# A change to a kernel

A Trainium2 kernel in raw Bass. Each change is traced through the code before it is run; then its result is given, and at the end why.

## The inputs

The reference program's inputs, by name, type and shape:

~~~text
r_dense: float32 [512, 128]
ids: int32 [512, 26]
tbl_0: float32 [1250, 128]
tbl_1: float32 [12500, 128]
tbl_2: float32 [125000, 128]
tbl_3: float32 [1000, 128]
tbl_4: float32 [1250, 128]
tbl_5: float32 [12500, 128]
tbl_6: float32 [1250, 128]
tbl_7: float32 [12500, 128]
tbl_8: float32 [1000, 128]
tbl_9: float32 [1000, 128]
tbl_10: float32 [12500, 128]
tbl_11: float32 [1000, 128]
tbl_12: float32 [12500, 128]
tbl_13: float32 [1000, 128]
tbl_14: float32 [1250, 128]
tbl_15: float32 [1250, 128]
tbl_16: float32 [1250, 128]
tbl_17: float32 [12500, 128]
tbl_18: float32 [1000, 128]
tbl_19: float32 [1250, 128]
tbl_20: float32 [12500, 128]
tbl_21: float32 [1250, 128]
tbl_22: float32 [1250, 128]
tbl_23: float32 [1250, 128]
tbl_24: float32 [12500, 128]
tbl_25: float32 [1250, 128]
W_top1: float32 [479, 512]
b_top1: float32 [512]
W_top2: float32 [512, 256]
b_top2: float32 [256]
W_top3: float32 [256, 1]
~~~

## The kernel

This version passes the check below.

~~~python
import numpy as np
import concourse.bass as bass
from concourse import mybir
from contextlib import ExitStack
P = 128
B = 512
D = 128
TILES = B // P
ROWS = [1250, 12500, 125000, 1000, 1250, 12500, 1250, 12500, 1000, 1000, 12500, 1000, 12500,
        1000, 1250, 1250, 1250, 12500, 1000, 1250, 12500, 1250, 1250, 1250, 12500, 1250]
TABLES = len(ROWS)
FEATURES = TABLES + 1
HIDDEN1, HIDDEN2 = 512, 256
N1 = HIDDEN1 // P
SELECT_PARTS = 125
SELECTED_COUNT = 8
SELECTED = sorted((f for f in range(TABLES) if ROWS[f] <= 1250), key=lambda f: ROWS[f])[:SELECTED_COUNT]
GATHERED = [f for f in range(TABLES) if f not in SELECTED]
PLACES = [ROWS[f] // SELECT_PARTS for f in SELECTED]
MAX_PLACES = max(PLACES)
CHUNK0 = [sum(PLACES[:k]) for k in range(SELECTED_COUNT + 1)]
ROW0_AT = {n: at for at, n in enumerate(sorted(set(PLACES)))}
GROUP = 4
GROUPS = -(-len(GATHERED) // GROUP)
SLOTS = 32
SLOT_FEATURE = [f + 1 for f in GATHERED] + [f + 1 for f in SELECTED] + [0]
DENSE_SLOT = FEATURES - 1
SELECT_SLOT0 = len(GATHERED)
MOVING = FEATURES - 1
FOUR = P // SLOTS
PRODUCT_COLS = FOUR * MOVING
PRODUCTS_PER_BANK = 4
BATCH_BANKS = 2
BATCH_PRODUCTS = BATCH_BANKS * PRODUCTS_PER_BANK
BATCHES = P // (BATCH_PRODUCTS * FOUR)
HALF = SLOTS // 2
WIDE = MOVING - HALF + 1
NARROW = HALF - 1
TAIL_COLUMNS = HALF - WIDE
BIAS_AT = WIDE * SLOTS
PACKED = 3 * P
assert BIAS_AT < PACKED and TAIL_COLUMNS * (TAIL_COLUMNS + 1) // 2 <= HALF
def packed_at(j):
    if j >= HALF:
        return SLOTS * (j - HALF)
    if j > TAIL_COLUMNS:
        w = HALF - j
        return SLOTS * w + HALF + w
    return HALF + j * (j - 1) // 2
PAIR_CHUNKS = PACKED // P
DENSE_CHUNK = PAIR_CHUNKS
CHUNKS1 = PAIR_CHUNKS + 1
WARM_UP_PRODUCTS = 14
ONEHOTS = 12
IDS_BUFFERS = 3
PART_BUFFERS = 3
AHEAD = 2
RAW_BUFFERS = 3
WEIGHT_LOADS = 3
WEIGHT_COLS = CHUNKS1 * HIDDEN1 // 2
LOADS = SELECTED_COUNT + WEIGHT_LOADS
def raw_landed_at(n):
    return sum(32 if m < SELECTED_COUNT else 16 for m in range(n % RAW_BUFFERS, n + 1, RAW_BUFFERS))
def schedule():
    groups = iter(range(GROUPS * TILES))
    def rows():
        yield "rows", next(groups)
    mlp = lambda t: ([("dense", t), ("pairsT", t)], [("layer1", t)], [("hiddenT", t)], [("layer2", t)])
    yield "warm_up", 0
    for k in range(SELECTED_COUNT):
        if k == 1:
            yield "dense_high", 0
        if k == SELECTED_COUNT // 2:
            yield "dense_low", 0
        yield "select", k
        yield from rows()
    for n in range(BATCHES):
        yield "products", n
        if n < WEIGHT_LOADS:
            yield "weights_in", n
        if n < 2 * GROUPS - SELECTED_COUNT:
            yield from rows()
    yield "pack", 0
    for t in range(1, TILES):
        for n, step in enumerate(mlp(t - 1)):
            yield "products", BATCHES * t + n
            if n == BATCHES - 1:
                yield "pack", t
            if t + 1 < TILES:
                yield from rows()
            yield from step
            if t + 1 < TILES and BATCHES - 1 > n >= 2 * BATCHES - 1 - GROUPS:
                yield from rows()
    for step in mlp(TILES - 1):
        yield from step
SCHEDULE = list(schedule())
def build(nc, idx, ids_by_table, dense_t, tables, w1, w2, b2, w3, out):
    fp32, fp32r, i32 = mybir.dt.float32, mybir.dt.float32r, mybir.dt.int32
    ALU, ACT = mybir.AluOpType, mybir.ActivationFunctionType
    with ExitStack() as ctx:
        def sb(name, shape, dt=fp32):
            return ctx.enter_context(nc.sbuf_tensor(name, shape, dt))
        def sem(name):
            return ctx.enter_context(nc.semaphore(name))
        idx_sb = sb("idx_sb", [P, TILES, TABLES], i32)
        ids_all = sb("ids_all", [P, IDS_BUFFERS, B], i32)
        ids_rel = sb("ids_rel", [P, IDS_BUFFERS, B])
        minus_row0 = sb("minus_row0", [P, len(ROW0_AT)])
        partition = sb("partition", [P, 1])
        identity = sb("identity", [P, P])
        raw = sb("raw", [P, RAW_BUFFERS, MAX_PLACES * D])
        table_h = sb("table_h", [P, PART_BUFFERS, MAX_PLACES, D], fp32r)
        table_l = sb("table_l", [P, PART_BUFFERS, MAX_PLACES, D], fp32r)
        onehot = sb("onehot", [P, ONEHOTS, B], fp32r)
        rows = sb("rows", [P, 2, len(GATHERED), D])
        featT = sb("featT", [P, TILES, P // FOUR, FOUR, SLOTS])
        denseT = sb("denseT", [P, B])
        dense_h = sb("dense_h", [P, B], fp32r)
        dense_l = sb("dense_l", [P, B], fp32r)
        diag = sb("diag", [P, 2, MOVING, SLOTS])
        narrow = sb("narrow", [P, NARROW, SLOTS])
        packed = sb("packed", [P, 2, PACKED])
        pairs_h = sb("pairs_h", [P, PAIR_CHUNKS, P], fp32r)
        pairs_l = sb("pairs_l", [P, PAIR_CHUNKS, P], fp32r)
        w1_h, w1_l = onehot[:, 0:CHUNKS1, :], onehot[:, CHUNKS1:2 * CHUNKS1, :]
        w2_h, w2_l = (onehot[:, at:at + N1 // 2, :].rearrange("p c (u n) -> p (c u) n", n=HIDDEN2)
                      for at in (2 * CHUNKS1, 2 * CHUNKS1 + N1 // 2))
        b2_all = sb("b2_all", [P, HIDDEN2])
        w3_all = sb("w3_all", [P, HIDDEN2])
        h1 = sb("h1", [P, N1, P])
        h1T_h = sb("h1T_h", [P, N1, P], fp32r)
        h1T_l = sb("h1T_l", [P, N1, P], fp32r)
        h2 = sb("h2", [P, HIDDEN2])
        h2_w3 = sb("h2_w3", [P, HIDDEN2])
        y = sb("y", [P, TILES])
        sums = ctx.enter_context(nc.psum_tensor("sums", [P, 2, 512], fp32))
        rowsT = ctx.enter_context(nc.psum_tensor("rowsT", [P, GROUP, P], fp32))
        mlpT = ctx.enter_context(nc.psum_tensor("mlpT", [P, N1, P], fp32))
        gram = ctx.enter_context(nc.psum_tensor("gram", [P, 2 * BATCH_BANKS, 512], fp32))
        idx_landed = sem("idx_landed")
        ids_landed = [sem(f"ids_landed{k}") for k in range(IDS_BUFFERS)]
        raw_landed = [sem(f"raw_landed{k}") for k in range(RAW_BUFFERS)]
        dense_landed = sem("dense_landed")
        b2_landed = sem("b2_landed")
        w3_landed = sem("w3_landed")
        rows_landed = [sem(f"rows_landed{s}") for s in range(len(GATHERED))]
        identity_zeroed = sem("identity_zeroed")
        identity_ready = sem("identity_ready")
        partition_ready = sem("partition_ready")
        row0_ready = sem("row0_ready")
        ids_rel_done = sem("ids_rel_done")
        padding_set = sem("padding_set")
        packed_set = sem("packed_set")
        load_high = sem("load_high")
        load_low = sem("load_low")
        dense_copied = sem("dense_copied")
        dense_high = sem("dense_high")
        dense_low = sem("dense_low")
        onehot_built = sem("onehot_built")
        chunk_selected = sem("chunk_selected")
        selected_copied = sem("selected_copied")
        rows_turned = sem("rows_turned")
        rows_copied = sem("rows_copied")
        products_done = sem("products_done")
        diag_by_dve = sem("diag_by_dve")
        diag_by_act = sem("diag_by_act")
        wide_turned = sem("wide_turned")
        narrow_turned = sem("narrow_turned")
        packed_by_dve = sem("packed_by_dve")
        packed_by_act = sem("packed_by_act")
        pairs_turned = sem("pairs_turned")
        pairs_high = sem("pairs_high")
        pairs_low = sem("pairs_low")
        h1_summed = sem("h1_summed")
        h1_done = sem("h1_done")
        h1_turned = sem("h1_turned")
        h1_high = sem("h1_high")
        h1_low = sem("h1_low")
        h2_summed = sem("h2_summed")
        h2_biased = sem("h2_biased")
        y_done = sem("y_done")
        stored = [sem(f"stored{t}") for t in range(TILES)]
        def slot_view(slot):
            return featT[:, :, :, :, slot].rearrange("p t g b -> p t b g")
        def by_sample(x):
            return x.rearrange("p (t b g) -> p t b g", t=TILES, b=FOUR)
        def group_slots(m):
            return range(GROUP * (m % GROUPS), min(GROUP * (m % GROUPS) + GROUP, len(GATHERED)))
        def high_low(n):
            if n < SELECTED_COUNT:
                cols = PLACES[n] * D
                return [x[0:SELECT_PARTS, n % PART_BUFFERS, 0:PLACES[n], :].rearrange("p r d -> p (r d)")
                        for x in (table_h, table_l)] + [SELECT_PARTS, cols]
            n -= SELECTED_COUNT
            if n < 2:
                half = CHUNKS1 // 2
                return [x[:, half * n:half * (n + 1), :].rearrange("p c n -> p (c n)")
                        for x in (w1_h, w1_l)] + [P, WEIGHT_COLS]
            return [x.rearrange("p c n -> p (c n)") for x in (w2_h, w2_l)] + [P, N1 * HIDDEN2]
        def table_parts(n):
            cols = PLACES[n] * D
            src = tables[SELECTED[n]].rearrange("(p r) d -> p (r d)", r=PLACES[n])
            return [(raw[lo:hi, n % RAW_BUFFERS, 0:cols], src[lo:hi]) for lo, hi in ((0, 112), (112, SELECT_PARTS))]
        block = ctx.enter_context(nc.Block())
        @block.sync
        def _(sp):
            sp.dma_start(idx_sb[:], idx.rearrange("p (t f) -> p t f", t=TILES)).then_inc(idx_landed, 16)
            for n in range(LOADS):
                buf = n % RAW_BUFFERS
                if n == 0:
                    continue
                if n < SELECTED_COUNT:
                    if n >= IDS_BUFFERS:
                        sp.wait_ge(ids_rel_done, n - IDS_BUFFERS + 1)
                    sp.dma_start(ids_all[:, n % IDS_BUFFERS, :], ids_by_table[n:n + 1, :].broadcast_to([P, B])
                                 ).then_inc(ids_landed[n % IDS_BUFFERS], 16)
                if n >= RAW_BUFFERS:
                    sp.wait_ge(load_low, n - RAW_BUFFERS + 1)
                if n < SELECTED_COUNT:
                    for dst, src in table_parts(n):
                        sp.dma_start(dst, src).then_inc(raw_landed[buf], 16)
                elif n < SELECTED_COUNT + 2:
                    half = n - SELECTED_COUNT
                    sp.dma_start(raw[:, buf, 0:WEIGHT_COLS], w1[:, WEIGHT_COLS * half:WEIGHT_COLS * (half + 1)]
                                 ).then_inc(raw_landed[buf], 16)
                else:
                    sp.dma_start(raw[:, buf, 0:N1 * HIDDEN2], w2).then_inc(raw_landed[buf], 16)
                if n == 1:
                    sp.dma_start(denseT[:], dense_t).then_inc(dense_landed, 16)
            sp.dma_start(b2_all[:], b2.broadcast_to([P, HIDDEN2])).then_inc(b2_landed, 16)
            sp.dma_start(w3_all[:], w3.broadcast_to([P, HIDDEN2])).then_inc(w3_landed, 16)
            out_by_tile = out.rearrange("(t p) o -> t p o", p=P)
            for t in range(TILES):
                sp.wait_ge(y_done, t + 1)
                sp.dma_start(out_by_tile[t], y[:, t:t + 1]).then_inc(stored[t], 16)
            for t in range(TILES):
                sp.wait_ge(stored[t], 16)
        @block.gpsimd
        def _(pool):
            nc.gpsimd.iota(partition[:], pattern=[[1, 1]], base=0, channel_multiplier=1,
                           allow_small_or_imprecise_dtypes=True).then_inc(partition_ready, 1)
            nc.gpsimd.memset(identity[:], 0.0).then_inc(identity_zeroed, 1)
            pool.wait_ge(identity_zeroed, 1)
            nc.gpsimd.affine_select(out=identity[:], in_=identity[:], compare_op=ALU.not_equal, fill=1.0, base=0,
                                    pattern=[[-1, P]], channel_multiplier=1).then_inc(identity_ready, 1)
            pool.wait_ge(idx_landed, 16)
            for t in range(TILES):
                for s, f in enumerate(GATHERED):
                    if t >= 1:
                        pool.wait_ge(rows_landed[s], 16 * t)
                    if t >= 2:
                        pool.wait_ge(rows_turned, GROUPS * (t - 2) + s // GROUP + 1)
                    pool.indirect_dma_start(
                        rows[:, t % 2, s, :], None, tables[f],
                        bass.IndirectOffsetOnAxis(ap=idx_sb[:, t, f:f + 1], axis=0)).then_inc(rows_landed[s], 16)
        def copy_diagonal(copy, n, samples):
            t, batch, half = n // BATCHES, n % BATCHES, n % 2
            for b in samples:
                src = gram[SLOTS * b:SLOTS * (b + 1), BATCH_BANKS * half:BATCH_BANKS * (half + 1),
                           0:PRODUCTS_PER_BANK * PRODUCT_COLS]
                src = src.rearrange("p k (g b j) -> p j k g b", g=PRODUCTS_PER_BANK, b=FOUR)[:, :, :, :, b]
                dst = diag[SLOTS * b:SLOTS * (b + 1), t % 2, :, BATCH_PRODUCTS * batch:BATCH_PRODUCTS * (batch + 1)]
                last = copy(dst.rearrange("p j (k g) -> p j k g", k=BATCH_BANKS), src)
            return last
        def pack_narrow(copy, t, columns):
            for j in columns:
                last = copy(packed[:, t % 2, packed_at(j):packed_at(j) + j], narrow[:, j - 1, 0:j])
            return last
        @block.scalar
        def _(act):
            def load_in(n):
                high, _, parts, cols = high_low(n)
                act.wait_ge(raw_landed[n % RAW_BUFFERS], raw_landed_at(n))
                if PART_BUFFERS <= n < SELECTED_COUNT:
                    act.wait_ge(chunk_selected, CHUNK0[n - PART_BUFFERS + 1])
                elif n >= SELECTED_COUNT:
                    act.wait_ge(chunk_selected, CHUNK0[SELECTED_COUNT])
                nc.scalar.copy(high, raw[0:parts, n % RAW_BUFFERS, 0:cols]).then_inc(load_high, 1)
            def ids_in(k):
                buf, at = k % IDS_BUFFERS, ROW0_AT[PLACES[k]]
                act.wait_ge(ids_landed[buf], 16 * (k // IDS_BUFFERS + 1))
                if k >= IDS_BUFFERS:
                    act.wait_ge(onehot_built, CHUNK0[k - IDS_BUFFERS + 1])
                nc.scalar.activation(ids_rel[0:SELECT_PARTS, buf, :], ids_all[0:SELECT_PARTS, buf, :], ACT.Identity,
                                     bias=minus_row0[0:SELECT_PARTS, at:at + 1]).then_inc(ids_rel_done, 1)
            act.dma_start(ids_all[:, 0, :], ids_by_table[0:1, :].broadcast_to([P, B])).then_inc(ids_landed[0], 16)
            for dst, src in table_parts(0):
                act.dma_start(dst, src).then_inc(raw_landed[0], 16)
            act.wait_ge(partition_ready, 1)
            for places, at in ROW0_AT.items():
                nc.scalar.activation(minus_row0[:, at:at + 1], partition[:], ACT.Identity,
                                     scale=-float(places)).then_inc(row0_ready, 1)
            act.wait_ge(row0_ready, len(ROW0_AT))
            for k in range(AHEAD):
                ids_in(k)
                load_in(k)
            for step, n in SCHEDULE:
                if step == "select":
                    if n + AHEAD < SELECTED_COUNT:
                        ids_in(n + AHEAD)
                        load_in(n + AHEAD)
                    act.wait_ge(chunk_selected, CHUNK0[n + 1])
                    nc.scalar.copy(slot_view(SELECT_SLOT0 + n), by_sample(sums[:, n % 2, :])
                                   ).then_inc(selected_copied, 1)
                elif step == "dense_high":
                    act.wait_ge(dense_landed, 16)
                    nc.scalar.copy(dense_h[:], denseT[:]).then_inc(dense_high, 1)
                elif step == "weights_in":
                    load_in(SELECTED_COUNT + n)
                elif step == "rows":
                    slots = group_slots(n)
                    act.wait_ge(rows_turned, n + 1)
                    dst = featT[:, n // GROUPS, :, :, slots[0]:slots[-1] + 1]
                    nc.scalar.copy(dst.rearrange("p g b f -> p f b g"),
                                   rowsT[:, 0:len(slots), :].rearrange("p f (b g) -> p f b g", b=FOUR)
                                   ).then_inc(rows_copied, 1)
                elif step == "products":
                    act.wait_ge(products_done, n + 1)
                    if n // BATCHES >= 2:
                        act.wait_ge(narrow_turned, n // BATCHES - 1)
                    copy_diagonal(nc.scalar.copy, n, (2, 3)).then_inc(diag_by_act, 1)
                elif step == "pack":
                    act.wait_ge(narrow_turned, n + 1)
                    act.wait_ge(wide_turned, n + 1)
                    pack_narrow(nc.scalar.copy, n, range(1, HALF, 2)).then_inc(packed_by_act, 1)
                elif step == "pairsT":
                    act.wait_ge(pairs_turned, n + 1)
                    if n >= 1:
                        act.wait_ge(h1_summed, n)
                    nc.scalar.copy(pairs_h[:], mlpT[:, 0:PAIR_CHUNKS, :]).then_inc(pairs_high, 1)
                elif step == "layer1":
                    act.wait_ge(h1_summed, n + 1)
                    if n >= 1:
                        act.wait_ge(h1_turned, n)
                    nc.scalar.activation(h1[:].rearrange("p c b -> p (c b)"), sums[:, 0, :],
                                         ACT.Relu).then_inc(h1_done, 1)
                elif step == "hiddenT":
                    act.wait_ge(h1_turned, n + 1)
                    if n >= 1:
                        act.wait_ge(h2_summed, n)
                    nc.scalar.copy(h1T_h[:], mlpT[:]).then_inc(h1_high, 1)
        @block.vector
        def _(dve):
            def load_in(n):
                high, low, parts, cols = high_low(n)
                dve.wait_ge(load_high, n + 1)
                if PART_BUFFERS <= n < SELECTED_COUNT:
                    dve.wait_ge(chunk_selected, CHUNK0[n - PART_BUFFERS + 1])
                elif n >= SELECTED_COUNT:
                    dve.wait_ge(chunk_selected, CHUNK0[SELECTED_COUNT])
                nc.vector.tensor_tensor(low, raw[0:parts, n % RAW_BUFFERS, 0:cols], high.bitcast(fp32),
                                        ALU.subtract).then_inc(load_low, 1)
            def build_onehots(k, places):
                for c in places:
                    n = CHUNK0[k] + c
                    if n >= ONEHOTS:
                        dve.wait_ge(chunk_selected, n - ONEHOTS + 1)
                    nc.vector.tensor_scalar(onehot[0:SELECT_PARTS, n % ONEHOTS, :],
                                            ids_rel[0:SELECT_PARTS, k % IDS_BUFFERS, :], float(c), None,
                                            ALU.is_equal).then_inc(onehot_built, 1)
            nc.vector.memset(packed[:, :, BIAS_AT:], 0.0).then_inc(packed_set, 1)
            dve.wait_ge(packed_set, 1)
            nc.vector.memset(packed[:, :, BIAS_AT:BIAS_AT + 1], 1.0).then_inc(packed_set, 1)
            nc.vector.memset(featT[:].rearrange("p t g b s -> p (t g b) s")[:, :, FEATURES:SLOTS], 0.0).then_inc(padding_set, 1)
            for step, n in SCHEDULE:
                if step == "select":
                    dve.wait_ge(ids_rel_done, n + 1)
                    middle = PLACES[n] // 2
                    if n == 0:
                        build_onehots(0, range(middle))
                        load_in(0)
                    else:
                        build_onehots(n, range(middle))
                    if n + 1 < SELECTED_COUNT:
                        load_in(n + 1)
                    build_onehots(n, range(middle, PLACES[n]))
                elif step == "dense_low":
                    dve.wait_ge(dense_high, 1)
                    nc.vector.tensor_copy(slot_view(DENSE_SLOT), by_sample(denseT[:])).then_inc(dense_copied, 1)
                    nc.vector.tensor_tensor(dense_l[:], denseT[:], dense_h[:].bitcast(fp32),
                                            ALU.subtract).then_inc(dense_low, 1)
                elif step == "weights_in":
                    load_in(SELECTED_COUNT + n)
                elif step == "products":
                    dve.wait_ge(products_done, n + 1)
                    if n // BATCHES >= 2:
                        dve.wait_ge(narrow_turned, n // BATCHES - 1)
                    copy_diagonal(nc.vector.tensor_copy, n, (0, 1)).then_inc(diag_by_dve, 1)
                elif step == "pack":
                    dve.wait_ge(diag_by_dve, BATCHES * (n + 1))
                    dve.wait_ge(diag_by_act, BATCHES * (n + 1))
                    if n >= 2:
                        dve.wait_ge(pairs_turned, n - 1)
                    nc.vector.transpose(packed[:, n % 2, 0:BIAS_AT],
                                        diag[:, n % 2, HALF - 1:, :].rearrange("p j g -> p (j g)")
                                        ).then_inc(wide_turned, 1)
                    if n >= 1:
                        dve.wait_ge(packed_by_act, n)
                        dve.wait_ge(packed_by_dve, n)
                    nc.vector.transpose(narrow[:].rearrange("p j i -> p (j i)"),
                                        diag[:, n % 2, 0:HALF - 1, :].rearrange("p j g -> p (j g)")
                                        ).then_inc(narrow_turned, 1)
                    dve.wait_ge(wide_turned, n + 1)
                    dve.wait_ge(narrow_turned, n + 1)
                    pack_narrow(nc.vector.tensor_copy, n, range(2, HALF, 2)).then_inc(packed_by_dve, 1)
                elif step == "pairsT":
                    dve.wait_ge(pairs_high, n + 1)
                    if n >= 1:
                        dve.wait_ge(h1_summed, n)
                    nc.vector.tensor_tensor(pairs_l[:], mlpT[:, 0:PAIR_CHUNKS, :], pairs_h[:].bitcast(fp32),
                                            ALU.subtract).then_inc(pairs_low, 1)
                elif step == "hiddenT":
                    dve.wait_ge(h1_high, n + 1)
                    if n >= 1:
                        dve.wait_ge(h2_summed, n)
                    nc.vector.tensor_tensor(h1T_l[:], mlpT[:], h1T_h[:].bitcast(fp32),
                                            ALU.subtract).then_inc(h1_low, 1)
                elif step == "layer2":
                    if n == 0:
                        dve.wait_ge(b2_landed, 16)
                        dve.wait_ge(w3_landed, 16)
                    else:
                        dve.wait_ge(y_done, n)
                    dve.wait_ge(h2_summed, n + 1)
                    nc.vector.tensor_tensor(h2[:], sums[:, 1, 0:HIDDEN2], b2_all[:], ALU.add).then_inc(h2_biased, 1)
                    dve.wait_ge(h2_biased, n + 1)
                    nc.vector.scalar_tensor_tensor(h2_w3[:], h2[:], 0.0, w3_all[:], ALU.max, ALU.mult,
                                                   accum_out=y[:, n:n + 1]).then_inc(y_done, 1)
        @block.tensor
        def _(pe):
            def passes(dst, chunks, left_h, left_l, right_h, right_l, low_ready, first=True, last=True):
                for c in chunks:
                    nc.tensor.matmul(dst, left_h[:, c, :], right_h[:, c, :], start=first and c == chunks[0], stop=False)
                    nc.tensor.matmul(dst, left_h[:, c, :], right_l[:, c, :], start=False, stop=False)
                pe.wait_ge(*low_ready)
                for c in chunks:
                    end = nc.tensor.matmul(dst, left_l[:, c, :], right_h[:, c, :], start=False,
                                           stop=last and c == chunks[-1])
                return end
            for step, n in SCHEDULE:
                if step == "warm_up":
                    pe.wait_ge(identity_ready, 1)
                    for _ in range(WARM_UP_PRODUCTS):
                        nc.tensor.matmul(gram[:, 0, 0:P], identity[:], identity[:], start=True, stop=True)
                elif step == "select":
                    pe.wait_ge(load_low, n + 1)
                    if n >= 2:
                        pe.wait_ge(selected_copied, n - 1)
                    for c in range(PLACES[n]):
                        m = CHUNK0[n] + c
                        pe.wait_ge(onehot_built, m + 1)
                        hot = onehot[0:SELECT_PARTS, m % ONEHOTS, :]
                        nc.tensor.matmul(sums[:, n % 2, :], table_h[0:SELECT_PARTS, n % PART_BUFFERS, c, :], hot,
                                         start=(c == 0), stop=False)
                        nc.tensor.matmul(sums[:, n % 2, :], table_l[0:SELECT_PARTS, n % PART_BUFFERS, c, :], hot,
                                         start=False, stop=(c == PLACES[n] - 1)).then_inc(chunk_selected, 1)
                elif step == "rows":
                    t = n // GROUPS
                    if n == 0:
                        pe.wait_ge(identity_ready, 1)
                    else:
                        pe.wait_ge(rows_copied, n)
                    for i, s in enumerate(group_slots(n)):
                        pe.wait_ge(rows_landed[s], 16 * (t + 1))
                        last = nc.tensor.transpose(rowsT[:, i, :], rows[:, t % 2, s, :], identity[:])
                    last.then_inc(rows_turned, 1)
                elif step == "products":
                    t, batch = divmod(n, BATCHES)
                    if n == 0:
                        pe.wait_ge(selected_copied, SELECTED_COUNT)
                        pe.wait_ge(dense_copied, 1)
                        pe.wait_ge(padding_set, 1)
                    if batch == 0:
                        pe.wait_ge(rows_copied, GROUPS * (t + 1))
                    if n >= 2:
                        pe.wait_ge(diag_by_dve, n - 1)
                        pe.wait_ge(diag_by_act, n - 1)
                    for m in range(BATCH_PRODUCTS):
                        four = featT[:, t, BATCH_PRODUCTS * batch + m]
                        col = PRODUCT_COLS * (m % PRODUCTS_PER_BANK)
                        dst = gram[:, BATCH_BANKS * (n % 2) + m // PRODUCTS_PER_BANK, col:col + PRODUCT_COLS]
                        last = nc.tensor.matmul(dst, four.rearrange("p b s -> p (b s)"), four[:, :, 1:FEATURES], start=True, stop=True)
                    last.then_inc(products_done, 1)
                elif step == "dense":
                    if n == 0:
                        pe.wait_ge(dense_low, 1)
                        pe.wait_ge(load_low, SELECTED_COUNT + 2)
                    else:
                        pe.wait_ge(h1_done, n)
                    w = [x[:, DENSE_CHUNK, :] for x in (w1_h, w1_l)]
                    d = [x[:, P * n:P * (n + 1)] for x in (dense_h, dense_l)]
                    for part, (left, right) in enumerate(((d[0], w[0]), (d[0], w[1]), (d[1], w[0]))):
                        nc.tensor.matmul(sums[:, 0, :], left, right, start=(part == 0), stop=False)
                elif step == "pairsT":
                    pe.wait_ge(packed_by_dve, n + 1)
                    pe.wait_ge(packed_by_act, n + 1)
                    if n == 0:
                        pe.wait_ge(packed_set, 2)
                    else:
                        pe.wait_ge(h1_low, n)
                    for c in range(PAIR_CHUNKS):
                        last = nc.tensor.transpose(mlpT[:, c, :], packed[:, n % 2, P * c:P * (c + 1)], identity[:])
                    last.then_inc(pairs_turned, 1)
                elif step == "layer1":
                    pe.wait_ge(pairs_high, n + 1)
                    passes(sums[:, 0, :], range(PAIR_CHUNKS), pairs_h, pairs_l, w1_h, w1_l,
                           low_ready=(pairs_low, n + 1), first=False).then_inc(h1_summed, 1)
                elif step == "hiddenT":
                    pe.wait_ge(h1_done, n + 1)
                    for c in range(N1):
                        last = nc.tensor.transpose(mlpT[:, c, :], h1[:, c, :], identity[:])
                    last.then_inc(h1_turned, 1)
                elif step == "layer2":
                    if n == 0:
                        pe.wait_ge(load_low, LOADS)
                    else:
                        pe.wait_ge(h2_biased, n)
                    pe.wait_ge(h1_high, n + 1)
                    passes(sums[:, 1, 0:HIDDEN2], range(N1), h1T_h, h1T_l, w2_h, w2_l,
                           low_ready=(h1_low, n + 1)).then_inc(h2_summed, 1)
def pair_row(a, b):
    return a * (FEATURES - 1) - a * (a - 1) // 2 + (b - a - 1)
def arrange_w1(w, b):
    arranged = np.zeros((CHUNKS1 * P, HIDDEN1), w.dtype)
    for j in range(1, FEATURES):
        for i in range(j):
            arranged[packed_at(j) + i] = w[pair_row(*sorted((SLOT_FEATURE[i], SLOT_FEATURE[j])))]
    arranged[BIAS_AT] = b
    arranged[DENSE_CHUNK * P:] = w[FEATURES * (FEATURES - 1) // 2:]
    return arranged.reshape(CHUNKS1, P, HIDDEN1).transpose(1, 0, 2).reshape(P, CHUNKS1 * HIDDEN1)
def kernel(**inputs):
    import concourse.bacc as bacc
    from concourse.bass_utils import run_bass_kernel_spmd
    ids, dense = np.asarray(inputs["ids"]), np.asarray(inputs["r_dense"])
    w2 = np.asarray(inputs["W_top2"])
    host = {
        "idx": ids.reshape(TILES, P, TABLES).transpose(1, 0, 2).reshape(P, TILES * TABLES),
        "ids_by_table": ids.T[SELECTED],
        "dense_t": dense.T,
        **{f"tbl_{f}": np.asarray(inputs[f"tbl_{f}"]) for f in range(TABLES)},
        "w1": arrange_w1(np.asarray(inputs["W_top1"]), np.asarray(inputs["b_top1"])),
        "w2": w2.reshape(N1, P, HIDDEN2).transpose(1, 0, 2).reshape(P, N1 * HIDDEN2),
        "b2": np.asarray(inputs["b_top2"]).reshape(1, HIDDEN2),
        "w3": np.asarray(inputs["W_top3"]).reshape(1, HIDDEN2),
    }
    host = {name: np.ascontiguousarray(a) for name, a in host.items()}
    nc = bacc.Bacc("TRN2", target_bir_lowering=False, num_devices=1)
    aps = {name: nc.dram_tensor(name, a.shape, mybir.dt.from_np(a.dtype), kind="ExternalInput").ap()
           for name, a in host.items()}
    out = nc.dram_tensor("y_out", (B, 1), mybir.dt.float32, kind="ExternalOutput").ap()
    build(nc, aps["idx"], aps["ids_by_table"], aps["dense_t"], [aps[f"tbl_{f}"] for f in range(TABLES)],
          aps["w1"], aps["w2"], aps["b2"], aps["w3"], out)
    return run_bass_kernel_spmd(nc, [host], core_ids=[0]).results[0]["y_out"]
~~~

## The check

Each version is built for the chip and then run in the instruction-level simulator with its race detector on. The run must end, and the outputs must be finite and agree with the reference within bounds. A version can fail by a data race, a semaphore race, a deadlock, NaN or inf, wrong values, a read of memory that it has not written, or a refusal by the build. The simulator fills memory that was never written with NaN and refuses most reads of bytes that still belong to an earlier tile.

## Change 1, to the kernel above

~~~diff
--- before.py
+++ after.py
@@ -50,7 +50,7 @@
 PAIR_CHUNKS = PACKED // P
 DENSE_CHUNK = PAIR_CHUNKS
 CHUNKS1 = PAIR_CHUNKS + 1
-WARM_UP_PRODUCTS = 14
+WARM_UP_PRODUCTS = 16
 ONEHOTS = 12
 IDS_BUFFERS = 3
 PART_BUFFERS = 3
@@ -59,6 +59,14 @@
 WEIGHT_LOADS = 3
 WEIGHT_COLS = CHUNKS1 * HIDDEN1 // 2
 LOADS = SELECTED_COUNT + WEIGHT_LOADS
+FIRST_PIECES = 2
+PIECES = 2
+PIECE_CHUNKS = 2
+HALF_HIDDEN1 = HIDDEN1 // 2
+def piece(p, chunks):
+    return range(PIECE_CHUNKS * p, min(PIECE_CHUNKS * (p + 1), chunks))
+def split_at(n):
+    return n + FIRST_PIECES
 def raw_landed_at(n):
     return sum(32 if m < SELECTED_COUNT else 16 for m in range(n % RAW_BUFFERS, n + 1, RAW_BUFFERS))
 def schedule():
@@ -76,18 +84,19 @@
         yield from rows()
     for n in range(BATCHES):
         yield "products", n
-        if n < WEIGHT_LOADS:
+        if n < 2:
             yield "weights_in", n
         if n < 2 * GROUPS - SELECTED_COUNT:
             yield from rows()
     yield "pack", 0
+    yield "weights_in", 2
     for t in range(1, TILES):
         for n, step in enumerate(mlp(t - 1)):
             yield "products", BATCHES * t + n
+            if t + 1 < TILES:
+                yield from rows()
             if n == BATCHES - 1:
                 yield "pack", t
-            if t + 1 < TILES:
-                yield from rows()
             yield from step
             if t + 1 < TILES and BATCHES - 1 > n >= 2 * BATCHES - 1 - GROUPS:
                 yield from rows()
@@ -127,7 +136,7 @@
                       for at in (2 * CHUNKS1, 2 * CHUNKS1 + N1 // 2))
         b2_all = sb("b2_all", [P, HIDDEN2])
         w3_all = sb("w3_all", [P, HIDDEN2])
-        h1 = sb("h1", [P, N1, P])
+        h1 = sb("h1", [P, HIDDEN1])
         h1T_h = sb("h1T_h", [P, N1, P], fp32r)
         h1T_l = sb("h1T_l", [P, N1, P], fp32r)
         h2 = sb("h2", [P, HIDDEN2])
@@ -172,7 +181,8 @@
         pairs_high = sem("pairs_high")
         pairs_low = sem("pairs_low")
         h1_summed = sem("h1_summed")
-        h1_done = sem("h1_done")
+        h1_by_act = sem("h1_by_act")
+        h1_by_dve = sem("h1_by_dve")
         h1_turned = sem("h1_turned")
         h1_high = sem("h1_high")
         h1_low = sem("h1_low")
@@ -197,6 +207,9 @@
                 return [x[:, half * n:half * (n + 1), :].rearrange("p c n -> p (c n)")
                         for x in (w1_h, w1_l)] + [P, WEIGHT_COLS]
             return [x.rearrange("p c n -> p (c n)") for x in (w2_h, w2_l)] + [P, N1 * HIDDEN2]
+        def column_pieces(n, cols):
+            step = cols // FIRST_PIECES if n == 0 else cols
+            return [slice(at, at + step) for at in range(0, cols, step)]
         def table_parts(n):
             cols = PLACES[n] * D
             src = tables[SELECTED[n]].rearrange("(p r) d -> p (r d)", r=PLACES[n])
@@ -207,15 +220,15 @@
             sp.dma_start(idx_sb[:], idx.rearrange("p (t f) -> p t f", t=TILES)).then_inc(idx_landed, 16)
             for n in range(LOADS):
                 buf = n % RAW_BUFFERS
-                if n == 0:
-                    continue
                 if n < SELECTED_COUNT:
                     if n >= IDS_BUFFERS:
                         sp.wait_ge(ids_rel_done, n - IDS_BUFFERS + 1)
                     sp.dma_start(ids_all[:, n % IDS_BUFFERS, :], ids_by_table[n:n + 1, :].broadcast_to([P, B])
                                  ).then_inc(ids_landed[n % IDS_BUFFERS], 16)
+                if n == 0:
+                    continue
                 if n >= RAW_BUFFERS:
-                    sp.wait_ge(load_low, n - RAW_BUFFERS + 1)
+                    sp.wait_ge(load_low, split_at(n - RAW_BUFFERS))
                 if n < SELECTED_COUNT:
                     for dst, src in table_parts(n):
                         sp.dma_start(dst, src).then_inc(raw_landed[buf], 16)
@@ -275,7 +288,9 @@
                     act.wait_ge(chunk_selected, CHUNK0[n - PART_BUFFERS + 1])
                 elif n >= SELECTED_COUNT:
                     act.wait_ge(chunk_selected, CHUNK0[SELECTED_COUNT])
-                nc.scalar.copy(high, raw[0:parts, n % RAW_BUFFERS, 0:cols]).then_inc(load_high, 1)
+                for piece_cols in column_pieces(n, cols):
+                    nc.scalar.copy(high[:, piece_cols], raw[0:parts, n % RAW_BUFFERS, piece_cols]
+                                   ).then_inc(load_high, 1)
             def ids_in(k):
                 buf, at = k % IDS_BUFFERS, ROW0_AT[PLACES[k]]
                 act.wait_ge(ids_landed[buf], 16 * (k // IDS_BUFFERS + 1))
@@ -283,7 +298,6 @@
                     act.wait_ge(onehot_built, CHUNK0[k - IDS_BUFFERS + 1])
                 nc.scalar.activation(ids_rel[0:SELECT_PARTS, buf, :], ids_all[0:SELECT_PARTS, buf, :], ACT.Identity,
                                      bias=minus_row0[0:SELECT_PARTS, at:at + 1]).then_inc(ids_rel_done, 1)
-            act.dma_start(ids_all[:, 0, :], ids_by_table[0:1, :].broadcast_to([P, B])).then_inc(ids_landed[0], 16)
             for dst, src in table_parts(0):
                 act.dma_start(dst, src).then_inc(raw_landed[0], 16)
             act.wait_ge(partition_ready, 1)
@@ -322,34 +336,42 @@
                 elif step == "pack":
                     act.wait_ge(narrow_turned, n + 1)
                     act.wait_ge(wide_turned, n + 1)
-                    pack_narrow(nc.scalar.copy, n, range(1, HALF, 2)).then_inc(packed_by_act, 1)
+                    pack_narrow(nc.scalar.copy, n, range(2, HALF, 2)).then_inc(packed_by_act, 1)
                 elif step == "pairsT":
-                    act.wait_ge(pairs_turned, n + 1)
                     if n >= 1:
                         act.wait_ge(h1_summed, n)
-                    nc.scalar.copy(pairs_h[:], mlpT[:, 0:PAIR_CHUNKS, :]).then_inc(pairs_high, 1)
+                    for p in range(PIECES):
+                        cs = piece(p, PAIR_CHUNKS)
+                        act.wait_ge(pairs_turned, PIECES * n + p + 1)
+                        nc.scalar.copy(pairs_h[:, cs[0]:cs[-1] + 1, :], mlpT[:, cs[0]:cs[-1] + 1, :]
+                                       ).then_inc(pairs_high, 1)
                 elif step == "layer1":
                     act.wait_ge(h1_summed, n + 1)
                     if n >= 1:
-                        act.wait_ge(h1_turned, n)
-                    nc.scalar.activation(h1[:].rearrange("p c b -> p (c b)"), sums[:, 0, :],
-                                         ACT.Relu).then_inc(h1_done, 1)
+                        act.wait_ge(h1_turned, PIECES * n)
+                    nc.scalar.activation(h1[:, 0:HALF_HIDDEN1], sums[:, 0, 0:HALF_HIDDEN1],
+                                         ACT.Relu).then_inc(h1_by_act, 1)
                 elif step == "hiddenT":
-                    act.wait_ge(h1_turned, n + 1)
                     if n >= 1:
                         act.wait_ge(h2_summed, n)
-                    nc.scalar.copy(h1T_h[:], mlpT[:]).then_inc(h1_high, 1)
+                    for p in range(PIECES):
+                        cs = piece(p, N1)
+                        act.wait_ge(h1_turned, PIECES * n + p + 1)
+                        nc.scalar.copy(h1T_h[:, cs[0]:cs[-1] + 1, :], mlpT[:, cs[0]:cs[-1] + 1, :]
+                                       ).then_inc(h1_high, 1)
         @block.vector
         def _(dve):
             def load_in(n):
                 high, low, parts, cols = high_low(n)
-                dve.wait_ge(load_high, n + 1)
                 if PART_BUFFERS <= n < SELECTED_COUNT:
                     dve.wait_ge(chunk_selected, CHUNK0[n - PART_BUFFERS + 1])
                 elif n >= SELECTED_COUNT:
                     dve.wait_ge(chunk_selected, CHUNK0[SELECTED_COUNT])
-                nc.vector.tensor_tensor(low, raw[0:parts, n % RAW_BUFFERS, 0:cols], high.bitcast(fp32),
-                                        ALU.subtract).then_inc(load_low, 1)
+                pieces = column_pieces(n, cols)
+                for at, piece_cols in enumerate(pieces):
+                    dve.wait_ge(load_high, split_at(n) - len(pieces) + at + 1)
+                    nc.vector.tensor_tensor(low[:, piece_cols], raw[0:parts, n % RAW_BUFFERS, piece_cols],
+                                            high[:, piece_cols].bitcast(fp32), ALU.subtract).then_inc(load_low, 1)
             def build_onehots(k, places):
                 for c in places:
                     n = CHUNK0[k] + c
@@ -390,7 +412,7 @@
                     dve.wait_ge(diag_by_dve, BATCHES * (n + 1))
                     dve.wait_ge(diag_by_act, BATCHES * (n + 1))
                     if n >= 2:
-                        dve.wait_ge(pairs_turned, n - 1)
+                        dve.wait_ge(pairs_turned, PIECES * (n - 1))
                     nc.vector.transpose(packed[:, n % 2, 0:BIAS_AT],
                                         diag[:, n % 2, HALF - 1:, :].rearrange("p j g -> p (j g)")
                                         ).then_inc(wide_turned, 1)
@@ -402,19 +424,31 @@
                                         ).then_inc(narrow_turned, 1)
                     dve.wait_ge(wide_turned, n + 1)
                     dve.wait_ge(narrow_turned, n + 1)
-                    pack_narrow(nc.vector.tensor_copy, n, range(2, HALF, 2)).then_inc(packed_by_dve, 1)
+                    pack_narrow(nc.vector.tensor_copy, n, range(1, HALF, 2)).then_inc(packed_by_dve, 1)
                 elif step == "pairsT":
-                    dve.wait_ge(pairs_high, n + 1)
                     if n >= 1:
                         dve.wait_ge(h1_summed, n)
-                    nc.vector.tensor_tensor(pairs_l[:], mlpT[:, 0:PAIR_CHUNKS, :], pairs_h[:].bitcast(fp32),
-                                            ALU.subtract).then_inc(pairs_low, 1)
+                    for p in range(PIECES):
+                        cs = piece(p, PAIR_CHUNKS)
+                        dve.wait_ge(pairs_high, PIECES * n + p + 1)
+                        nc.vector.tensor_tensor(pairs_l[:, cs[0]:cs[-1] + 1, :], mlpT[:, cs[0]:cs[-1] + 1, :],
+                                                pairs_h[:, cs[0]:cs[-1] + 1, :].bitcast(fp32),
+                                                ALU.subtract).then_inc(pairs_low, 1)
+                elif step == "layer1":
+                    dve.wait_ge(h1_summed, n + 1)
+                    if n >= 1:
+                        dve.wait_ge(h1_turned, PIECES * n)
+                    nc.vector.tensor_scalar(h1[:, HALF_HIDDEN1:], sums[:, 0, HALF_HIDDEN1:], 0.0, None,
+                                            ALU.max).then_inc(h1_by_dve, 1)
                 elif step == "hiddenT":
-                    dve.wait_ge(h1_high, n + 1)
                     if n >= 1:
                         dve.wait_ge(h2_summed, n)
-                    nc.vector.tensor_tensor(h1T_l[:], mlpT[:], h1T_h[:].bitcast(fp32),
-                                            ALU.subtract).then_inc(h1_low, 1)
+                    for p in range(PIECES):
+                        cs = piece(p, N1)
+                        dve.wait_ge(h1_high, PIECES * n + p + 1)
+                        nc.vector.tensor_tensor(h1T_l[:, cs[0]:cs[-1] + 1, :], mlpT[:, cs[0]:cs[-1] + 1, :],
+                                                h1T_h[:, cs[0]:cs[-1] + 1, :].bitcast(fp32),
+                                                ALU.subtract).then_inc(h1_low, 1)
                 elif step == "layer2":
                     if n == 0:
                         dve.wait_ge(b2_landed, 16)
@@ -428,14 +462,17 @@
                                                    accum_out=y[:, n:n + 1]).then_inc(y_done, 1)
         @block.tensor
         def _(pe):
-            def passes(dst, chunks, left_h, left_l, right_h, right_l, low_ready, first=True, last=True):
-                for c in chunks:
-                    nc.tensor.matmul(dst, left_h[:, c, :], right_h[:, c, :], start=first and c == chunks[0], stop=False)
-                    nc.tensor.matmul(dst, left_h[:, c, :], right_l[:, c, :], start=False, stop=False)
-                pe.wait_ge(*low_ready)
-                for c in chunks:
-                    end = nc.tensor.matmul(dst, left_l[:, c, :], right_h[:, c, :], start=False,
-                                           stop=last and c == chunks[-1])
+            def passes(dst, tile, chunks, left_h, left_l, right_h, right_l, high_ready, low_ready, first=True):
+                for p in range(PIECES):
+                    pe.wait_ge(high_ready, PIECES * tile + p + 1)
+                    for c in piece(p, chunks):
+                        nc.tensor.matmul(dst, left_h[:, c, :], right_h[:, c, :], start=first and c == 0, stop=False)
+                        nc.tensor.matmul(dst, left_h[:, c, :], right_l[:, c, :], start=False, stop=False)
+                for p in range(PIECES):
+                    pe.wait_ge(low_ready, PIECES * tile + p + 1)
+                    for c in piece(p, chunks):
+                        end = nc.tensor.matmul(dst, left_l[:, c, :], right_h[:, c, :], start=False,
+                                               stop=(c == chunks - 1))
                 return end
             for step, n in SCHEDULE:
                 if step == "warm_up":
@@ -443,11 +480,14 @@
                     for _ in range(WARM_UP_PRODUCTS):
                         nc.tensor.matmul(gram[:, 0, 0:P], identity[:], identity[:], start=True, stop=True)
                 elif step == "select":
-                    pe.wait_ge(load_low, n + 1)
+                    if n >= 1:
+                        pe.wait_ge(load_low, split_at(n))
                     if n >= 2:
                         pe.wait_ge(selected_copied, n - 1)
                     for c in range(PLACES[n]):
                         m = CHUNK0[n] + c
+                        if n == 0 and c % (PLACES[0] // FIRST_PIECES) == 0:
+                            pe.wait_ge(load_low, c // (PLACES[0] // FIRST_PIECES) + 1)
                         pe.wait_ge(onehot_built, m + 1)
                         hot = onehot[0:SELECT_PARTS, m % ONEHOTS, :]
                         nc.tensor.matmul(sums[:, n % 2, :], table_h[0:SELECT_PARTS, n % PART_BUFFERS, c, :], hot,
@@ -484,9 +524,10 @@
                 elif step == "dense":
                     if n == 0:
                         pe.wait_ge(dense_low, 1)
-                        pe.wait_ge(load_low, SELECTED_COUNT + 2)
+                        pe.wait_ge(load_low, split_at(SELECTED_COUNT + 1))
                     else:
-                        pe.wait_ge(h1_done, n)
+                        pe.wait_ge(h1_by_act, n)
+                        pe.wait_ge(h1_by_dve, n)
                     w = [x[:, DENSE_CHUNK, :] for x in (w1_h, w1_l)]
                     d = [x[:, P * n:P * (n + 1)] for x in (dense_h, dense_l)]
                     for part, (left, right) in enumerate(((d[0], w[0]), (d[0], w[1]), (d[1], w[0]))):
@@ -497,27 +538,26 @@
                     if n == 0:
                         pe.wait_ge(packed_set, 2)
                     else:
-                        pe.wait_ge(h1_low, n)
-                    for c in range(PAIR_CHUNKS):
-                        last = nc.tensor.transpose(mlpT[:, c, :], packed[:, n % 2, P * c:P * (c + 1)], identity[:])
-                    last.then_inc(pairs_turned, 1)
+                        pe.wait_ge(h1_low, PIECES * n)
+                    for p in range(PIECES):
+                        for c in piece(p, PAIR_CHUNKS):
+                            last = nc.tensor.transpose(mlpT[:, c, :], packed[:, n % 2, P * c:P * (c + 1)], identity[:])
+                        last.then_inc(pairs_turned, 1)
                 elif step == "layer1":
-                    pe.wait_ge(pairs_high, n + 1)
-                    passes(sums[:, 0, :], range(PAIR_CHUNKS), pairs_h, pairs_l, w1_h, w1_l,
-                           low_ready=(pairs_low, n + 1), first=False).then_inc(h1_summed, 1)
+                    passes(sums[:, 0, :], n, PAIR_CHUNKS, pairs_h, pairs_l, w1_h, w1_l, pairs_high, pairs_low,
+                           first=False).then_inc(h1_summed, 1)
                 elif step == "hiddenT":
-                    pe.wait_ge(h1_done, n + 1)
-                    for c in range(N1):
-                        last = nc.tensor.transpose(mlpT[:, c, :], h1[:, c, :], identity[:])
-                    last.then_inc(h1_turned, 1)
+                    for p, half_done in enumerate((h1_by_act, h1_by_dve)):
+                        pe.wait_ge(half_done, n + 1)
+                        for c in piece(p, N1):
+                            last = nc.tensor.transpose(mlpT[:, c, :], h1[:, P * c:P * (c + 1)], identity[:])
+                        last.then_inc(h1_turned, 1)
                 elif step == "layer2":
                     if n == 0:
-                        pe.wait_ge(load_low, LOADS)
+                        pe.wait_ge(load_low, split_at(LOADS - 1))
                     else:
                         pe.wait_ge(h2_biased, n)
-                    pe.wait_ge(h1_high, n + 1)
-                    passes(sums[:, 1, 0:HIDDEN2], range(N1), h1T_h, h1T_l, w2_h, w2_l,
-                           low_ready=(h1_low, n + 1)).then_inc(h2_summed, 1)
+                    passes(sums[:, 1, 0:HIDDEN2], n, N1, h1T_h, h1T_l, w2_h, w2_l, h1_high, h1_low).then_inc(h2_summed, 1)
 def pair_row(a, b):
     return a * (FEATURES - 1) - a * (a - 1) // 2 + (b - a - 1)
 def arrange_w1(w, b):
~~~

### Trace

1. The diff in order. Warm-up products go from 14 to 16 on gram bank 0. New helpers `piece` and `split_at` appear. `weights_in` 2 moves behind `pack` 0, and `rows` moves in front of `pack`. `h1` becomes [P, 512]. `h1_done` splits into `h1_by_act` and `h1_by_dve`. Load 0 gets two column pieces, so `load_high` and `load_low` count differently. The ids DMA for table 0 moves from the scalar queue to SP. The odd and even narrow columns swap owners. `pairsT` and `hiddenT` run in two pieces through `mlpT`, `pairs_h/l` and `h1T_h/l`. `layer1` is shared by ScalarE and VectorE on `sums` bank 0. `passes` takes the semaphores per piece, and the PE waits are rescaled.

2. Constants. There are 8 selected tables and 18 gathered ones, so GROUPS = 5. BATCHES = 128/(8·4) = 4, CHUNKS1 = 4, N1 = 4, LOADS = 11. `PLACES[0]` = 8. For pairs, `piece(0,3)` = 0,1 and `piece(1,3)` = 2. For hidden, the pieces are 0,1 and 2,3.

3. Do the load counts fit? Load 0 increments twice, each later load once, so load n is complete at n + 2 = `split_at(n)`. VectorE waits on `load_high` at `split_at(n) - len(pieces) + at + 1`: 1 and 2 for n = 0, 3 for n = 1, 12 for n = 10. SP at n = 3 waits `load_low` >= 2, and at n = 10 it waits for 9, which is load 7, the previous user of raw buffer 1. PE layer2 waits for 12. All agree.

4. Does select 0 read the right half? cols = 1024, pieces are 0:512 and 512:1024, and chunk c = 4 begins at column 512. PE waits `load_low` 1 at c = 0 and 2 at c = 4. VectorE builds onehots 0 to 3, then load 0, then load 1, then onehots 4 to 7. Load 1 needs `load_high` 3, which ScalarE reaches before the schedule loop since AHEAD = 2. No cycle forms.

5. ids for table 0: SP issues it to `ids_all` buffer 0 with `ids_landed[0]` += 16, and the scalar issue is removed, so 16·(k//3+1) still counts once per use. Reuse at n = 3 waits `ids_rel_done` >= 1. `raw_landed[0]` still receives 32 from the scalar queue before SP's load 3, which waits for `load_low` 2.

6. Does the schedule still produce 20 row groups? Select gives 8, products of tile 0 give 2, and tiles 1 and 2 give 4 + 1 each. PE runs products, rows, step; ScalarE runs products, rows, pack. ScalarE's `rows_turned` wait depends only on PE and the gathers, whose waits concern tile t-2. VectorE's pack needs `diag_by_act`, incremented before ScalarE's rows. ScalarE's pack then waits on VectorE. No loop. Load 10 after pack 0 writes onehot slots 8 to 11, gated by `CHUNK0[8]`, and is finished before PE's layer2 at tile 0.

7. Is the swapped packing sound? ScalarE takes j = 2,4,…,14 and VectorE 1,3,…,15; together every column 1 to 15 once. Both engines wait for wide and narrow turns. VectorE's overwrite of `narrow` waits for both pack counts. Reuse of `packed` at n = 2 waits `pairs_turned` >= 2, both pieces of tile 0. These close.

8. Buffer reuse in `h1`: both halves wait `h1_turned` >= 2n, and PE transposes chunks 0,1 after `h1_by_act` and 2,3 after `h1_by_dve`, matching columns 0:256 and 256:512. Dense of tile n waits for both counts before its start matmul on `sums` bank 0. The new `tensor_scalar` with max has one PSUM input and an SBUF fp32 output, which is legal. `pairs_h` reuse waits `h1_summed` n, and `h1T_h` reuse waits `h2_summed` n.

9. The PSUM banks in `pairsT`. `mlpT` is [P, 4, 128] fp32, 4·128·4 = 2048 bytes, exactly one bank. PE transposes chunks 0 and 1, increments `pairs_turned` to 1, and proceeds straight to chunk 2 with no wait. ScalarE, released by `act.wait_ge(pairs_turned, PIECES * n + p + 1)` at 1, reads chunks 0:2 over all 128 partitions. Does anything order the write of chunk 2 against this read? PE has no wait between the pieces, and ScalarE's wait for 2 stands only before its second copy. Nothing does. The bytes are disjoint, but bank and quadrants are the same. The Trainium skill's PSUM page states that two engines on one bank and quadrant at once raise PSUM_COLLISION even at disjoint columns.

10. The same bank between ScalarE and VectorE. After the first copy `pairs_high` = 1 releases VectorE to read `mlpT` chunks 0:2, while ScalarE may read chunk 2 as soon as `pairs_turned` is 2. Formerly a single copy followed by a single subtraction kept these apart. `hiddenT` repeats both forms: PE may write chunks 2,3 while ScalarE reads 0,1, since its `half_done` wait concerns `h1` only.

11. `layer1`: both engines wait for `h1_summed` n + 1 and then read `sums[:, 0, 0:256]` and `sums[:, 0, 256:]`. They share one 2 KiB bank and all four quadrants, with no semaphore between the reads. The same page counts read against read as a collision too. By contrast `copy_diagonal` splits one bank by samples 0,1 and 2,3, that is partitions 0 to 63 and 64 to 127, different quadrants, which the page allows.

12. Values: within `mlpT` the later transposes' start flags clear bits, not data, and chunks 0,1 are complete when read. `passes` has start only at c = 0 of its first piece for layer2, and `first=False` keeps the dense sum in layer1. Apart from the collision the arithmetic stays right, and every wait count is reachable.

13. Weighing: counts, reuse and legality hold. The fault met first is in `pairsT` of tile 0, where PE's transpose into chunk 2 of `mlpT` is unordered with ScalarE's read of chunks 0,1 in the same bank; the unordered reads of `layer1` follow. The forecast is a PSUM bank conflict reported as a race. The remaining doubt is whether the detector judges by bank or only by overlapping bytes; by bytes alone nothing found would fail.

Verdict before the run: it fails with a data race (chance of passing: 36 in 100).

### Result

The version failed with a data race.

~~~text
PsumBankConflict: PSUM bank conflict (core 0): Activation READ(mlpT) and the earlier PE WRITE(mlpT) both use PSUM bank 3, partitions 0-31, and nothing orders them: the earlier instruction is PE instruction #238 and engine Activation is only synchronized with PE instructions through #237.
Prior Instruction I-1433 :  PE Matmult out=[dt.float32@mlpT_set+256:[[512, 128], [1, 128]]] in=[dt.float32@identity_set:[[128, 128], [1, 128]], dt.float32@packed_set+256:[[768, 128], [1, 128]]] start_tensor_calc=True stop_tensor_calc=True is_transpose=True tile_size=(128, 128) tile_position=(0, 0)  update:S[pairs_turned]++1
Current Instruction I-546 : ACT TensorCopy wait:S[pairs_turned]>=1 out=[dt.float32r@pairs_h_set:[[384, 128], [1, 256]]] in=[dt.float32@mlpT_set:[[512, 128], [1, 256]]]  update:S[pairs_high]++1
~~~

## Trying a fix

Step 9 found this: Activation I-546, released at pairs_turned 1, reads mlpT bank 3 beside PE #238 (I-1433). Order whole-bank writes, ScalarE copies and VectorE reads, also in hiddenT (step 10); give layer1's readers (step 11) separate quadrants, with hiddenT awaiting both.

~~~diff
--- before.py
+++ after.py
@@ -63,5 +63,5 @@
 PIECES = 2
 PIECE_CHUNKS = 2
-HALF_HIDDEN1 = HIDDEN1 // 2
+HALF_PARTS = P // 2
 def piece(p, chunks):
     return range(PIECE_CHUNKS * p, min(PIECE_CHUNKS * (p + 1), chunks))
@@ -343,5 +343,5 @@
                     for p in range(PIECES):
                         cs = piece(p, PAIR_CHUNKS)
-                        act.wait_ge(pairs_turned, PIECES * n + p + 1)
+                        act.wait_ge(pairs_turned, PIECES * (n + 1))
                         nc.scalar.copy(pairs_h[:, cs[0]:cs[-1] + 1, :], mlpT[:, cs[0]:cs[-1] + 1, :]
                                        ).then_inc(pairs_high, 1)
@@ -350,5 +350,5 @@
                     if n >= 1:
                         act.wait_ge(h1_turned, PIECES * n)
-                    nc.scalar.activation(h1[:, 0:HALF_HIDDEN1], sums[:, 0, 0:HALF_HIDDEN1],
+                    nc.scalar.activation(h1[0:HALF_PARTS, :], sums[0:HALF_PARTS, 0, :],
                                          ACT.Relu).then_inc(h1_by_act, 1)
                 elif step == "hiddenT":
@@ -357,5 +357,5 @@
                     for p in range(PIECES):
                         cs = piece(p, N1)
-                        act.wait_ge(h1_turned, PIECES * n + p + 1)
+                        act.wait_ge(h1_turned, PIECES * (n + 1))
                         nc.scalar.copy(h1T_h[:, cs[0]:cs[-1] + 1, :], mlpT[:, cs[0]:cs[-1] + 1, :]
                                        ).then_inc(h1_high, 1)
@@ -431,5 +431,5 @@
                     for p in range(PIECES):
                         cs = piece(p, PAIR_CHUNKS)
-                        dve.wait_ge(pairs_high, PIECES * n + p + 1)
+                        dve.wait_ge(pairs_high, PIECES * (n + 1))
                         nc.vector.tensor_tensor(pairs_l[:, cs[0]:cs[-1] + 1, :], mlpT[:, cs[0]:cs[-1] + 1, :],
                                                 pairs_h[:, cs[0]:cs[-1] + 1, :].bitcast(fp32),
@@ -439,5 +439,5 @@
                     if n >= 1:
                         dve.wait_ge(h1_turned, PIECES * n)
-                    nc.vector.tensor_scalar(h1[:, HALF_HIDDEN1:], sums[:, 0, HALF_HIDDEN1:], 0.0, None,
+                    nc.vector.tensor_scalar(h1[HALF_PARTS:, :], sums[HALF_PARTS:, 0, :], 0.0, None,
                                             ALU.max).then_inc(h1_by_dve, 1)
                 elif step == "hiddenT":
@@ -446,5 +446,5 @@
                     for p in range(PIECES):
                         cs = piece(p, N1)
-                        dve.wait_ge(h1_high, PIECES * n + p + 1)
+                        dve.wait_ge(h1_high, PIECES * (n + 1))
                         nc.vector.tensor_tensor(h1T_l[:, cs[0]:cs[-1] + 1, :], mlpT[:, cs[0]:cs[-1] + 1, :],
                                                 h1T_h[:, cs[0]:cs[-1] + 1, :].bitcast(fp32),
@@ -548,6 +548,7 @@
                            first=False).then_inc(h1_summed, 1)
                 elif step == "hiddenT":
-                    for p, half_done in enumerate((h1_by_act, h1_by_dve)):
-                        pe.wait_ge(half_done, n + 1)
+                    pe.wait_ge(h1_by_act, n + 1)
+                    pe.wait_ge(h1_by_dve, n + 1)
+                    for p in range(PIECES):
                         for c in piece(p, N1):
                             last = nc.tensor.transpose(mlpT[:, c, :], h1[:, P * c:P * (c + 1)], identity[:])
~~~

PE finishes its transposes before ScalarE reads mlpT, and VectorE reads only after both ScalarE copies. PE's matmuls still start on the first high piece. Layer1 reads lie in partitions 0 to 63 and 64 to 127, as copy_diagonal's do. Every awaited count is produced by instructions that do not wait, within the same tile, for what the instructions awaiting that count make, so no cycle forms. The remaining risk is an unrelated fault in the moved loads or schedule that the first stop hid; a pass is likely. Chance of passing: 90 in 100.

The patched version passed the check.

The run confirms that the patched version passes; it was not run on a chip. The patch cures the fault. It gives up the overlap, inside `pairsT` and `hiddenT`, of transposes with ScalarE copies and of those copies with VectorE's subtractions, and `hiddenT`'s early start after half of `layer1`. The matmuls can still start on the first high piece. No run tested the `hiddenT` and `layer1` hunks alone.

## Why change 1 failed

The rule, from the message and the Trainium skill's PSUM page: accesses of two engines to one bank and quadrant must be ordered, whatever the bytes. In the earlier kernel `pairs_turned` rose once per tile, after the last transpose, and VectorE followed one whole copy; `hiddenT` had the same form, and ScalarE alone read `sums` bank 0 in `layer1`. A chip would be harmed if the accesses coincide: the page gives error 1004 and wrong data for colliding reads.

The trace in hindsight. The verdict was right, and step 9 decided it. Step 6 is false in "depends only on PE and the gathers": the PE's rows step also waits on `rows_copied`, and the products before it on `diag_by_dve` and `diag_by_act`. Its "whose waits concern tile t-2" is incomplete: each gather from tile 1 on also waits on `rows_landed[s]` for its own gather of tile t-1. No cycle follows. The result settles the doubt of step 13: the detector does not judge by overlapping bytes alone, since it reported disjoint bytes of one bank. The further pairs of steps 10 and 11 follow from the same rule, but no run reports them; the patched version orders those of step 10 and puts the two reads of step 11 in different quadrants.

To carry over. When a PSUM tile is handed over in pieces, or its read is shared between two engines, work out the bank and quadrants of each piece and check that waits, direct or through a chain, order the accesses wherever two engines meet in one, even on disjoint columns.
